# Row-combine step of the inverse transform: reversed sine slots and one DVE instruction covering both halves of a row group

A Trainium2 kernel in raw Bass, reviewed for correctness before it was run.

## The reference

~~~python
import numpy as np
import jax
import jax.numpy as jnp
def _softmax(x, axis=-1):
    return jax.nn.softmax(x, axis=axis)
def _gelu(x):
    return jax.nn.gelu(x, approximate=True)
def _silu(x):
    return jax.nn.silu(x)
def _sigmoid(x):
    return jax.nn.sigmoid(x)
def _layernorm(x, axis=-1, eps=1e-5):
    m = jnp.mean(x, axis=axis, keepdims=True)
    v = jnp.var(x, axis=axis, keepdims=True)
    return (x - m) / jnp.sqrt(v + eps)
def _scatter_add(tgt, idx, src, axis=0):
    return tgt.at[idx].add(src)
def _segment_sum(src, seg, n):
    return jax.ops.segment_sum(src, seg, n)
kernel_name = 'mk_conv_seq_d1_conv_nhwc768_a81cee'
def setup_inputs(seed: int = 0):
    np.random.seed(seed)
    _w = jnp.asarray
    def _rec_inputs():
        import jax
        import jax.numpy as jnp
        _gk = jax.random.key(seed)
        x = -4.65e-05 + 0.9999 * jax.random.normal(jax.random.fold_in(_gk, 1), (4, 128, 128, 768), jnp.float32)
        return x
    x = _rec_inputs()
    def _L0_conv_setup():
        import jax, jax.numpy as jnp
        import numpy as np
        B, H, W, C = (4, 128, 128, 768)
        NUM_BLOCKS = 8
        BLOCK = C // NUM_BLOCKS
        HSF = 1
        SCALE = 0.02
        LAMBD = 0.01
        HARD_FRAC = 1.0
        def softshrink(v, lambd):
            return jnp.where(v > lambd, v - lambd, jnp.where(v < -lambd, v + lambd, 0.0))
        key = jax.random.key(seed)
        ks = jax.random.split(key, 5)
        return {'x': jax.random.normal(ks[0], (B, H, W, C), dtype=jnp.float32), 'w1': SCALE * jax.random.normal(ks[1], (2, NUM_BLOCKS, BLOCK, BLOCK * HSF), dtype=jnp.float32), 'b1': SCALE * jax.random.normal(ks[2], (2, NUM_BLOCKS, BLOCK * HSF), dtype=jnp.float32), 'w2': SCALE * jax.random.normal(ks[3], (2, NUM_BLOCKS, BLOCK * HSF, BLOCK), dtype=jnp.float32), 'b2': SCALE * jax.random.normal(ks[4], (2, NUM_BLOCKS, BLOCK), dtype=jnp.float32)}
    _L0_conv_all = _L0_conv_setup()
    _L0_conv_in = {k: v for k, v in _L0_conv_all.items() if k in ('w1', 'b1', 'w2', 'b2', )}
    del _L0_conv_all
    return {
        "x": x,
        "L0_conv_w1": _L0_conv_in["w1"],
        "L0_conv_b1": _L0_conv_in["b1"],
        "L0_conv_w2": _L0_conv_in["w2"],
        "L0_conv_b2": _L0_conv_in["b2"],
    }
def reference(x, L0_conv_w1, L0_conv_b1, L0_conv_w2, L0_conv_b2):
    import jax
    import jax.numpy as jnp
    def _L0_conv_ref(x, w1, b1, w2, b2):
        import jax, jax.numpy as jnp
        import numpy as np
        B, H, W, C = (4, 128, 128, 768)
        NUM_BLOCKS = 8
        BLOCK = C // NUM_BLOCKS
        HSF = 1
        SCALE = 0.02
        LAMBD = 0.01
        HARD_FRAC = 1.0
        def softshrink(v, lambd):
            return jnp.where(v > lambd, v - lambd, jnp.where(v < -lambd, v + lambd, 0.0))
        bias = x
        dtype = x.dtype
        xf = jnp.fft.rfft2(x.astype(jnp.float32), axes=(1, 2), norm='ortho')
        b, h, wf, c = xf.shape
        xf = xf.reshape(b, h, wf, NUM_BLOCKS, BLOCK)
        total_modes = H * W // 2 + 1
        kept = min(int(total_modes * HARD_FRAC), wf)
        xr = jnp.real(xf[:, :, :kept])
        xi = jnp.imag(xf[:, :, :kept])
        o1r = jax.nn.relu(jnp.einsum('bhwni,nio->bhwno', xr, w1[0]) - jnp.einsum('bhwni,nio->bhwno', xi, w1[1]) + b1[0])
        o1i = jax.nn.relu(jnp.einsum('bhwni,nio->bhwno', xi, w1[0]) + jnp.einsum('bhwni,nio->bhwno', xr, w1[1]) + b1[1])
        o2r = jnp.einsum('bhwno,noi->bhwni', o1r, w2[0]) - jnp.einsum('bhwno,noi->bhwni', o1i, w2[1]) + b2[0]
        o2i = jnp.einsum('bhwno,noi->bhwni', o1i, w2[0]) + jnp.einsum('bhwno,noi->bhwni', o1r, w2[1]) + b2[1]
        o2r = softshrink(o2r, LAMBD)
        o2i = softshrink(o2i, LAMBD)
        if kept < wf:
            pad = [(0, 0), (0, 0), (0, wf - kept), (0, 0), (0, 0)]
            o2r = jnp.pad(o2r, pad)
            o2i = jnp.pad(o2i, pad)
        xc = (o2r + 1j * o2i).reshape(b, h, wf, c)
        out = jnp.fft.irfft2(xc, s=(H, W), axes=(1, 2), norm='ortho').astype(dtype)
        return out + bias
    def _gn(v, G=32, eps=1e-5):
        B_, H_, W_, C_ = v.shape
        g = v.reshape(B_, H_, W_, G, C_ // G)
        m = jnp.mean(g, axis=(1, 2, 4), keepdims=True)
        s = jnp.var(g, axis=(1, 2, 4), keepdims=True)
        return ((g - m) / jnp.sqrt(s + eps)).reshape(v.shape)
    def _ln_c(v, eps=1e-6):
        m = jnp.mean(v, axis=-1, keepdims=True)
        s = jnp.var(v, axis=-1, keepdims=True)
        return (v - m) / jnp.sqrt(s + eps)
    def _ln_t(v, eps=1e-5):
        m = jnp.mean(v, axis=-1, keepdims=True)
        s = jnp.var(v, axis=-1, keepdims=True)
        return (v - m) / jnp.sqrt(s + eps)
    def _to_tokens(v):
        B_, H_, W_, C_ = v.shape
        return v.reshape(B_, H_ * W_, C_)
    def _from_tokens(t, like):
        return t.reshape(like.shape)
    x = _L0_conv_ref(x, L0_conv_w1, L0_conv_b1, L0_conv_w2, L0_conv_b2)
    return x
_drawn_inputs = setup_inputs
def setup_inputs(seed=0):
    import zlib
    import numpy as np
    out = dict(_drawn_inputs(seed))
    spreads = {}
    factors = {'L0_conv_b1': 8.0}
    for name, (base, spread) in spreads.items():
        noise = np.random.default_rng([zlib.crc32(name.encode()), seed]).standard_normal(out[name].shape)
        drawn = base * np.exp(spread * noise) if base else spread * noise
        out[name] = jnp.asarray(drawn.astype(out[name].dtype))
    for name, factor in factors.items():
        out[name] = (out[name] * factor).astype(out[name].dtype)
    return out
~~~

## The kernel before

This version passed the check below.

Parts that the change does not touch are left out, as marked.

~~~python
from contextlib import ExitStack
import concourse.bass as bass
from concourse import mybir
ACT = mybir.ActivationFunctionType
ALU = mybir.AluOpType
F32 = mybir.dt.float32
F32R = mybir.dt.float32r
B, H, W, C = 4, 128, 128, 768
NB = 8
CB = C // NB
LAMBD = 0.01
HC = H // 2 + 1
HS = H // 2 - 1
HALF = 64
KW = W // 2 + 1
PAIRS = 2
STEPS = B * NB // PAIRS
BIG = 128
SMALL = 2 * CB - BIG
CUT = BIG - CB
CG = 4
LINE_SIZES = [CG] * 22 + [3, 2, 2, 1]
LINE_GROUPS = [(sum(LINE_SIZES[:i]), n) for i, n in enumerate(LINE_SIZES)]
NG = len(LINE_GROUPS)
assert sum(LINE_SIZES) == CB and NG % 2 == 0
RING = 5
def packer_a(g):
    return "act" if g < RING + 2 or g % 3 != 1 else "dve"
def mover(stage, g):
    if stage == 0:
        return "act" if g < 4 or g % 4 == 2 else "dve"
    return "dve" if g >= 21 and g % 2 else "act"
def upto(owner, g, who):
    return sum(owner(i) == who for i in range(g + 1))
PACKED_A = {who: upto(packer_a, NG - 1, who) for who in ("act", "dve")}
MOVED = {who: [upto(lambda g, s=s: mover(s, g), NG - 1, who) for s in (0, 1)] for who in ("act", "dve")}
GROUP_PAIRS = [[(k, 64 - k) for k in ks] for ks in
               [(1, 2, 3, 4), (0, 5, 6, 7)] + [range(k, k + 4) for k in range(8, 28, 4)] + [(28, 29), (30, 31)]]
GROUP_PAIRS.append([(32, None)])
NU = len(GROUP_PAIRS)
EDGES = 1
PARTS = [(u, h) for u in range(NU) for h in range(-(-len(GROUP_PAIRS[u]) // 2))]
NP = len(PARTS)
EARLY = RING * CG
FOLD_ROWS = 10
FOLDS = -(-HALF // FOLD_ROWS)
FOLD_IN = {1: (0, 1), 2: (2,), 3: (3,), 4: (4,), 5: (5,), 6: (6,)}
HG = 5
NF = HC // HG
AREA = 60 * H + 28 * CB
FIRST_LINES = 22
STORE_AFTER = (1, 3, 5, 7, 9, 11, 12)
LOAD_ROWS = 16
PIECES = HALF // LOAD_ROWS
STORE_OF_PIECE = (1, 3, 5, 6)
LOAD_AFTER = {2: 0, 4: 1, 6: 2}
COLS = {}
_at = 0
for _name, _n in (("fwd_w", W), ("fwd_w_odd", W), ("fwd_h", H), ("inv_h", H), ("inv_w_even", HALF), ("inv_w_odd", HALF),
                  ("merge_even", H), ("merge_odd", H)):
    COLS[_name] = (_at, _at + _n)
    _at += _n
TABLE = _at
FWD = 2 * W
MIX = {}
_at = 0
for _name, _n in (("w1_small_small", 2 * SMALL), ("w1_big", 2 * CB), ("w2_big", 2 * CB), ("w1_small_big", BIG),
                  ("w2_small", 2 * CB), ("b1", 2), ("b2", 2 * CB)):
    MIX[_name] = (_at, _at + _n)
    _at += _n
MIXED = _at
def transform_table():
    import numpy as np
    def cos(a, b):
        k = np.outer(a, b) % 128
        v = np.cos(2 * np.pi * k / 128)
        v[(k == 32) | (k == 96)] = 0.0
        return v
    def sin(a, b):
        return cos(a, b) * 0 + np.where(np.outer(a, b) % 64 == 0, 0.0, np.sin(2 * np.pi * (np.outer(a, b) % 128) / 128))
    n = np.concatenate([np.arange(0, 128, 2), np.arange(1, 128, 2)])
    kw = np.arange(1, 64)
    slot_kw = np.concatenate([np.arange(1, 32), [32], 64 - np.arange(1, 32)])
    kh = np.concatenate([np.arange(0, 65), -np.arange(1, 64)])
    fwd_w = np.zeros((128, 128))
    fwd_w[:, 0] = 1.0
    fwd_w[:, 1] = 1.0 - 2.0 * (n % 2)
    fwd_w[:, 2::2] = cos(n, slot_kw)
    fwd_w[:, 3::2] = -sin(n, slot_kw)
    fwd_w_odd = np.zeros((128, 128))
    fwd_w_odd[:, 0:2] = -fwd_w[:, 0:2]
    fwd_w_odd[:, 2::2] = fwd_w[:, 3::2]
    fwd_w_odd[:, 3::2] = -fwd_w[:, 2::2]
    half = np.arange(0, 65)
    fwd_h = np.zeros((128, 128))
    fwd_h[0:63] = cos(kw, kh)
    fwd_h[63] = 0.5 - (kh % 2)
    fwd_h[64:127] = sin(kw[::-1], kh)
    fwd_h[127] = 0.5
    inv_h = np.concatenate([cos(kh, half), sin(kh, kw)], 1)
    k = np.arange(1, 32)
    even, odd = n[:64], n[64:]
    inv_even, inv_odd = np.zeros((128, 64)), np.zeros((128, 64))
    for t, w in (("even", even), ("odd", odd)):
        c, d = 2.0 * cos(k, w), 2.0 * sin(k, w)
        c32, d32 = 2.0 * cos([32], w)[0], 2.0 * sin([32], w)[0]
        if t == "even":
            inv_even[0], inv_even[1:32], inv_even[32], inv_even[33:64] = 1.0, c, c32, -d
            inv_odd[64], inv_odd[65:96], inv_odd[96], inv_odd[97:128] = -1.0, -c, -c32, -d
        else:
            inv_even[64], inv_even[65:96], inv_even[96], inv_even[97:128] = 1.0, -d, -d32, c
            inv_odd[0], inv_odd[1:32], inv_odd[32], inv_odd[33:64] = -1.0, -d, -d32, -c
    flip = (kh[:, None] == -kh[None, :]) | ((kh[:, None] + kh[None, :]) == 128)
    eye = np.eye(128)
    merge_even = (eye + flip) / 2
    merge_odd = (eye - flip) / 2
    return np.concatenate([fwd_w / 128, fwd_w_odd / 128, fwd_h, inv_h, inv_even / 128, inv_odd / 128,
                           merge_even, merge_odd], 1).astype(np.float32)
def mixing_layout(w1, b1, w2, b2):
    import numpy as np
    w1, b1, w2, b2 = (np.asarray(a, dtype=np.float32) for a in (w1, b1, w2, b2))
    out = np.zeros((NB, 128, MIXED), np.float32)
    def part(name):
        a, b = MIX[name]
        return out[:, :, a:b]
    for name, w in (("w1_big", w1), ("w2_big", w2)):
        o = part(name)
        o[:, 0:CB, 0:CB], o[:, 0:CB, CB:] = w[0], w[1]
        o[:, CB:, 0:CB], o[:, CB:, CB:] = w[1][:, 0:CUT], w[0][:, 0:CUT]
    for lo in (0, SMALL):
        rows = slice(lo, lo + SMALL)
        o = part("w1_small_big")
        o[:, rows, 0:CB], o[:, rows, CB:] = w1[1][:, CUT:], w1[0][:, CUT:, 0:CUT]
        o = part("w2_small")
        o[:, rows, 0:CB], o[:, rows, CB:] = w2[1][:, CUT:], w2[0][:, CUT:]
        part("w1_small_small")[:, rows, rows] = w1[0][:, CUT:, CUT:]
        part("b1")[:, rows, 1] = b1[1][:, CUT:]
    part("b1")[:, 0:CB, 0], part("b1")[:, CB:, 0] = b1[0], b1[1][:, 0:CUT]
    part("b2")[:] = np.concatenate([b2[0], b2[1]], 1)[:, None, :]
    return out
def build(nc, x, mix, table, out):
    with ExitStack() as ctx:
        def sb(name, shape, dt=F32):
            return ctx.enter_context(nc.sbuf_tensor(name, shape, dt))
        def sem(name):
            return ctx.enter_context(nc.semaphore(name))
        def base():
            return -(-nc.sbuf_base // 32) * 32
        def over(name, shape, dt, at, words):
            return nc.alloc_sbuf_tensor_at(name, shape, dt, offset=at + 4 * words)
        area = base()
        sb("area", [128, AREA])
        zbig = [over(f"zbig{j}", [128, 8 * H], F32, area, 8 * H * j) for j in range(2)]
        zhi = over("zhi", [128, 8 * H], F32R, area, 16 * H)
        zlo = over("zlo", [128, 8 * H], F32R, area, 24 * H)
        zsmall_hi = [over(f"zsmall_hi{j}", [128, 4 * H], F32R, area, (32 + 4 * j) * H) for j in range(2)]
        zsmall_lo = [over(f"zsmall_lo{j}", [128, 4 * H], F32R, area, (40 + 4 * j) * H) for j in range(2)]
        hbig = over("hbig", [128, 8 * H], F32, area, 48 * H)
        hsmall = over("hsmall", [128, 4 * H], F32, area, 56 * H)
        biased = [over(f"biased{j}", [128, 8 * CB], F32, area, 60 * H + 8 * CB * j) for j in range(2)]
        clamped = over("clamped", [128, 8 * CB], F32, area, 60 * H + 16 * CB)
        edge = over("edge", [128, 2, 2 * CB], F32, area, 60 * H + 24 * CB)
        ucopy = [over(f"ucopy{g}", [128, HG, CB], F32, area, AREA - (NF - g) * HG * CB) for g in range(NF)]
        tab = sb("tab", [128, TABLE])
        xs = [sb(f"x{p}", [W, H, CB]) for p in range(PAIRS)]
        ydg = sb("ydg", [128, 128, CB])
        yedge = sb("yedge", [128, 4, CB])
        row0 = sb("row0", [128, CB])
        wts = sb("wts", [128, MIXED])
        w1hi = sb("w1hi", [128, 3 * BIG], F32R)
        w1lo = sb("w1lo", [128, 3 * BIG], F32R)
        rings = sb("rings", [128, RING * CG, 128])
        ring = [rings[:, j * CG:(j + 1) * CG, :] for j in range(RING)]
        ps = ctx.enter_context(nc.psum_tensor("ps", [128, 8, 512], F32))
        fwd_loaded = sem("fwd_loaded")
        table_loaded = sem("table_loaded")
        cleared = sem("cleared")
        x_loaded = [[sem(f"x_loaded{p}_{i}") for i in range(PIECES)] for p in range(PAIRS)]
        stored = [[sem(f"stored{p}_{i}") for i in range(PIECES)] for p in range(PAIRS)]
        weights_loaded = sem("weights_loaded")
        signs_set = sem("signs_set")
        row0_done = sem("row0_done")
        row0_copied = sem("row0_copied")
        row0_moved = sem("row0_moved")
        pair_sums = sem("pair_sums")
        pairs_folded = sem("pairs_folded")
        line_packed_act = sem("line_packed_act")
        line_packed_dve = sem("line_packed_dve")
        line_done = sem("line_done")
        line_act = sem("line_act")
        line_dve = sem("line_dve")
        edges_copied = sem("edges_copied")
        zbig_done = sem("zbig_done")
        zsmall_done = sem("zsmall_done")
        zbig_ready = sem("zbig_ready")
        zsmall_hi_ready = sem("zsmall_hi_ready")
        zsmall_ready = sem("zsmall_ready")
        small_mixed = sem("small_mixed")
# ... lines 199 to 220 left out
        v_done = sem("v_done")
        uv_ready = sem("uv_ready")
        y_plus = sem("y_plus")
        batch_ready = [sem(f"batch_ready{i}") for i in range(len(STORE_AFTER))]
# ... lines 225 to 237 left out
        Z_BANK, BIG_BANK, SMALL_BANK, OUT_BANK = 0, 1, 3, 4
        E_BANK = OUT_BANK + 1
        ROW0_BANK = 2
        FIRST_BANK = 5
        def line_bank(stage, g):
            return (g + FIRST_BANK) % 8 if stage == 0 else g % 8
        def row_bank(g):
            return 2 * ((g + 1) % 4)
        def lines_before(q, stage, g):
# ... lines 247 to 275 left out
        def group_slots(g):
            c, n = LINE_GROUPS[g]
            return slice(c, c + n), ring[g % RING][:, 0:n, :]
        def spectrum(kw):
            if kw in (0, KW - 1):
                return yedge, (0 if kw == 0 else 2)
# ... lines 282 to 307 left out
        def odd_rows(g):
            return max(HG * g, 1), min(HG * g + HG, H // 2)
        def mirror(t, a, b):
            return t[:, H - a:H - b:-1, :]
        with nc.Block() as block:
            @block.sync
            def _(sp):
                sp.dma_start(tab[:, 0:FWD], table[:, 0:FWD]).then_inc(fwd_loaded, 16)
                def load_piece(n, b, p, i):
                    src = x[bass.ds(b, 1), :, :, bass.ds(n * CB, CB)].rearrange("o h (m t) c -> (o t) m h c", t=2)
                    a, e = i * LOAD_ROWS, (i + 1) * LOAD_ROWS
                    for lo, hi in ((a, e + (e == HALF)), (H + 1 - e, H + 1 - max(a, 1))):
                        for t in range(2):
                            sp.dma_start(xs[p][t * HALF:(t + 1) * HALF, lo:hi, :],
                                         src[t, :, lo:hi, :]).then_inc(x_loaded[p][i], 16)
                def load_x(n, b, p):
                    for i in range(PIECES):
# ... lines 325 to 333 left out
                def load_weights(n):
                    sp.dma_start(wts[:], mix[bass.ds(n, 1)].rearrange("o p c -> (o p) c")).then_inc(weights_loaded, 16)
                load_x(0, 0, 0)
                sp.dma_start(tab[:, FWD:TABLE], table[:, FWD:TABLE]).then_inc(table_loaded, 16)
# ... lines 338 to 369 left out
            def _(pe):
                def forward_lines(q, p):
                    pe.wait_ge(uv_ready, NF * q + NF - 3)
                    for g in range(NG):
                        bank = line_bank(0, g)
                        if g > 7:
                            wait_moved(pe, q, 0, g - 8)
                        elif g % 2 and g < 7:
                            pe.wait_ge(uv_ready, NF * q + NF - 3 + (g + 1) // 2)
                        who = packer_a(g)
                        pe.wait_ge(line_pack_sems[who], PACKED_A[who] * q + upto(packer_a, g, who))
# ... lines 381 to 425 left out
                def fwd_small(q, u):
                    if u > 1:
                        pe.wait_ge(zbig_ready, NP * q + last_part(u))
                    for k, pair in enumerate(GROUP_PAIRS[u]):
                        for i, kw in enumerate(pair):
                            if kw is not None:
                                t, s = spectrum(kw)
                                mm = pe.matmul(ps[i * SMALL:(i + 1) * SMALL, z_bank(u, "small"), k * H:(k + 1) * H],
                                               t[:, s + 1, CUT:CB], mat("fwd_h"), start=True, stop=True)
                    mm.then_inc(zsmall_done, 1)
                def mix1_whole(q, u):
# ... lines 437 to 441 left out
                    for i in range(halves(u)):
                        cols = slice(i * n, (i + 1) * n)
                        o = ps[:, BIG_BANK + i, 0:n]
                        pe.matmul(o, w1_parts(w1lo)[1], zhi[:, cols], start=True, stop=False)
                        pe.matmul(o, w1_parts(w1hi)[1], zhi[:, cols], start=False, stop=False)
                    if u:
                        pe.wait_ge(hsmall_ready, NU * q + u)
                    pe.wait_ge(zlo_ready, NU * q + u + 1)
                    pe.wait_ge(zsmall_ready, NU * q + u + 1)
                    for i in range(halves(u)):
                        cols = slice(i * n, (i + 1) * n)
                        mm = pe.matmul(ps[:, BIG_BANK + i, 0:n], w1_parts(w1hi)[1], zlo[:, cols], start=False, stop=False)
                    mm.then_inc(split_read, 1)
                    r = small_rows(u)
                    o = ps[0:r, SMALL_BANK, 0:n]
                    hi, lo = (w1_parts(w)[0][0:r, 0:r] for w in (w1hi, w1lo))
                    zh, zl = (z[u % 2][0:r, 0:n] for z in (zsmall_hi, zsmall_lo))
                    pe.matmul(o, lo, zh, start=True, stop=False)
                    pe.matmul(o, hi, zh, start=False, stop=False)
                    pe.matmul(o, hi, zl, start=False, stop=False)
                def mix1_columns(q, u):
                    n = len(evens(u)) * H
                    for i in range(halves(u)):
                        mm = pe.matmul(ps[i * SMALL:(i + 1) * SMALL, SMALL_BANK, 0:n],
                                       mix_part("w1_big")[:, BIG:2 * CB], zbig[u % 2][:, i * n:(i + 1) * n],
                                       start=False, stop=True)
                    mm.then_inc(small_mixed, 1)
                def mix1_rows(q, u):
                    n = len(evens(u)) * H
                    hi, lo = w1_parts(w1hi)[2], w1_parts(w1lo)[2]
                    zh, zl = zsmall_hi[u % 2], zsmall_lo[u % 2]
                    for w, z, stop in ((lo, zh, False), (hi, zh, False), (hi, zl, True)):
                        for i in range(halves(u)):
                            half = slice(i * SMALL, (i + 1) * SMALL)
                            mm = pe.matmul(ps[:, BIG_BANK + i, 0:n], w[half], z[half, 0:n], start=False, stop=stop)
                    mm.then_inc(big_mixed, 1)
                def mix2_outputs(u, h):
                    for k in range(len(part_pairs(u, h))):
                        for i in range(halves(u)):
                            yield (ps[:, out_banks(u, h).start + i, k * 2 * CB:(k + 1) * 2 * CB], 2 * h + k, i, k == 0)
                def mix2_whole(q, u):
                    pe.wait_ge(hbig_ready, NU * q + u + 1)
                    n = len(evens(u))
                    for h in range(-(-n // 2)):
                        if set_before(u, h):
                            pe.wait_ge(bias_done, NP * q + set_before(u, h))
                        for o, pair, i, first in mix2_outputs(u, h):
                            k = i * n + pair
                            mm = pe.matmul(o, hbig[:, k * H:(k + 1) * H], mix_part("w2_big"),
                                           start=first, stop=False, skip_group_check=True)
                    mm.then_inc(hbig_read, 1)
                def mix2_rows(q, u):
                    pe.wait_ge(hsmall_ready, NU * q + u + 1)
                    for h in range(-(-len(evens(u)) // 2)):
                        for o, pair, i, _ in mix2_outputs(u, h):
                            half = slice(i * SMALL, (i + 1) * SMALL)
                            mm = pe.matmul(o, hsmall[half, pair * H:(pair + 1) * H], mix_part("w2_small")[half],
                                           start=False, stop=True, skip_group_check=True)
                        mm.then_inc(mix2_done, 1)
                def merge(q):
                    pe.wait_ge(shrunk, NP * q + part_at(EDGES, 0))
                    pe.wait_ge(bias_done, NP * q + part_at(NU - 3, 0))
                    o = ps[:, E_BANK, 0:2 * CB].rearrange("p (k c) -> p k c", k=2)
                    pe.matmul(o, mat("merge_even"), edge[:, :, 0:CB], start=True, stop=False)
                    pe.matmul(o, mat("merge_odd"), edge[:, :, CB:2 * CB], start=False, stop=True).then_inc(merge_done, 1)
                def keep_warm(q, n):
                    pe.wait_ge(zsmall_ready, NU * q + NU)
                    for i in range(n):
                        pe.matmul(ps[:, Z_BANK, 0:H], mat("inv_h"), mat("fwd_h"), start=True, stop=True)
                def quarters(g, cols):
                    a, b = odd_rows(g)
                    top, low = slice(0, HALF), slice(HALF, W)
                    v, u = (ps[:, row_bank(g) + i, 0:n * CB].rearrange("p (h c) -> p h c", c=CB)[:, :, cols]
                            for i, n in ((1, b - a), (0, HG)))
                    yv, yu = ydg[:, HC + a - 1:HC + b - 1, cols], ydg[:, HG * g:HG * g + HG, cols]
                    even, odd = mat("inv_w_even"), mat("inv_w_odd")
                    pe.matmul(v[low], odd[top], yv[top], start=True, stop=True)
                    mv = pe.matmul(v[top], odd[low], yv[low], start=True, stop=True)
                    pe.matmul(u[top], even[top], yu[top], start=True, stop=True)
                    mu = pe.matmul(u[low], even[low], yu[low], start=True, stop=True)
                    return mv, mu
                def rows(q, g):
                    if g >= 4:
                        pe.wait_ge(uv_ready, NF * q + NF + g - 3)
                        pe.sem_inc(row_banks_free, 1)
                    mv, mu = quarters(g, slice(0, CB))
                    mv.then_inc(v_done, 1)
                    mu.then_inc(u_done, 1)
                def first_rows(q):
                    c = LINE_GROUPS[FIRST_LINES][0]
                    lines_moved(q, 1, FIRST_LINES - 1)
                    pe.sem_inc(row_banks_free, 1)
                    quarters(0, slice(0, c))
                    lines_moved(q, 1)
                    pe.sem_inc(row_banks_free, 1)
                    mv, mu = quarters(0, slice(c, CB))
                    mv.then_inc(v_done, 1)
                    mu.then_inc(u_done, 1)
                def to_inverse(q, t, p):
                    forward_lines(q, p)
                    pe.wait_ge(table_loaded, 16)
                    lines_moved(q, 0)
                    pe.wait_ge(row0_moved, 32 * (q + 1))
                    for it in range(NU):
                        fwd_big(q, it, 0)
                        if it == 1 and p == 0:
                            pe.wait_ge(signs_set, t + 1)
                            pe.wait_ge(w1lo_ready, t + 1)
# ... lines 550 to 571 left out
                def step(t, last):
                    for p in range(PAIRS):
                        q = t * PAIRS + p
                        keep_warm(q, 4)
                        transform_row0(q + 1, 1 - p)
                        inverse_lines(q)
                        first_rows(q)
                        for g in range(1, NF):
                            rows(q, g)
                        if not (last and p == PAIRS - 1):
                            to_inverse(q + 1, t + p, 1 - p)
                pe.wait_ge(fwd_loaded, 16)
# ... lines 584 to 590 left out
            def _(act):
# ... lines 592 to 608 left out
                def copy_row0(q):
                    act.wait_ge(row0_done, q + 1)
                    act.copy(row0[:], ps[:, ROW0_BANK, 0:CB]).then_inc(row0_copied, 1)
                def move_row0(q):
                    act.wait_ge(row0_copied, q + 1)
                    act.dma_start(ydg[127:128, :, :], row0[:]).then_inc(row0_moved, 16)
                    act.dma_start(yedge[127:128, 0:4:2, :],
                                  row0[0:2]).then_inc(row0_moved, 16)
                def copy_big(q, u, h):
                    if u == 0 and h == 0:
                        wait_batch(act, q - 1, NF - 1)
                    act.wait_ge(zbig_done, NP * q + part_at(u, h))
                    if u >= 2:
                        act.wait_ge(big_mixed, NU * q + u - 1)
                    k, n, m = len(part_pairs(u, h)) * H, len(evens(u)) * H, halves(u)
                    dst = zbig[u % 2][:, 0:m * n].rearrange("p (i n) -> p i n", i=m)[:, :, 2 * h * H:2 * h * H + k]
                    act.copy(dst, ps[:, z_bank(u, h), 0:m * k].rearrange("p (i n) -> p i n", i=m)).then_inc(zbig_ready, 1)
                def round_big(q, u):
                    act.wait_ge(zbig_ready, NP * q + last_part(u))
# ... lines 628 to 631 left out
                def round_small(q, u):
# ... lines 633 to 636 left out
                    act.copy(zsmall_hi[u % 2][0:r, 0:n],
                             ps[0:r, z_bank(u, "small"), 0:n]).then_inc(zsmall_hi_ready, 1)
                def relu(q, u):
                    n, r, m = len(evens(u)) * H, small_rows(u), halves(u)
# ... lines 641 to 644 left out
                    act.activation(hbig[:, 0:m * n].rearrange("p (i n) -> p i n", i=m),
                                   ps[:, BIG_BANK:BIG_BANK + m, 0:n], ACT.Relu, bias=b1[:, 0:1]).then_inc(hbig_ready, 1)
                    act.wait_ge(small_mixed, NU * q + u + 1)
                    if u:
# ... lines 649 to 651 left out
                def step(t, last):
                    for p in range(PAIRS):
# ... lines 654 to 680 left out
                        act.copy(ydg[:, 0:2, :].rearrange("p k c -> p (k c)"),
                                 ps[:, E_BANK, 0:2 * CB]).then_inc(merged, 1)
                        act.wait_ge(row0_moved, 32 * (q + 1))
                        copy_row0(q + 1)
# ... lines 685 to 687 left out
                        if not (last and p == PAIRS - 1):
                            act.wait_ge(pairs_folded, FOLDS * (q + 2))
                            act.wait_ge(line_done, lines_before(q + 1, 0, 0))
                            for g in range(RING):
                                pack_lines(q + 1, 1 - p, g)
                            act.wait_ge(v_done, NF * q + NF)
                            act.wait_ge(u_done, NF * q + NF)
                            move_row0(q + 1)
                act.wait_ge(cleared, 1)
# ... lines 697 to 705 left out
            def _(dve):
                def fold(q, p, i):
                    a, b = fold_rows(i)
                    xp, xm = xs[p][:, a:b, :], mirror(xs[p], a, b)
                    if i == FOLDS - 1:
                        edges = xs[p][:, 0:HALF + 1:HALF, :]
                        dve.tensor_tensor(edges, edges, edges, ALU.add)
                    dve.tensor_tensor(xp, xp, xm, ALU.add).then_inc(pair_sums, 1)
                    dve.wait_ge(pair_sums, FOLDS * q + i + 1)
                    dve.scalar_tensor_tensor(xm, xm, -2.0, xp, ALU.mult, ALU.add).then_inc(pairs_folded, 1)
                def pack_lines(q, p, g):
                    dve.wait_ge(line_done, lines_before(q, 0, g - RING) + 1)
# ... lines 718 to 723 left out
                def lines(q, p, stage):
                    for g in range(NG):
# ... lines 726 to 728 left out
                        if stage == 0:
                            n = g + RING
                            if n < NG and packer_a(n) == "dve":
                                pack_lines(q, p, n)
                        else:
                            n = g + RING
                            if n < NG:
                                pack(q, n)
                def copy_edges(q):
                    for who in ("act", "dve"):
                        dve.wait_ge(line_sems[who], moved_count(q, 0, NG - 1, who))
                    dve.tensor_copy(yedge[0:HALF, 0:4:2, :], ydg[0:HALF, 0:2, :])
                    dve.tensor_copy(yedge[HALF:127, 1:4:2, :], ydg[HALF:127, 0:2, :]).then_inc(edges_copied, 1)
                def split_weights(t):
                    dve.wait_ge(w1hi_ready, t + 1)
# ... lines 744 to 746 left out
                def remainder(q, u):
# ... lines 748 to 751 left out
                    dve.wait_ge(zsmall_hi_ready, NU * q + u + 1)
                    dve.tensor_tensor(zsmall_lo[u % 2][0:r, 0:n], ps[0:r, z_bank(u, "small"), 0:n],
                                      zsmall_hi[u % 2][0:r, 0:n], ALU.subtract).then_inc(zsmall_ready, 1)
                def shrink(q, u, h):
                    pairs, m = part_pairs(u, h), halves(u)
                    ne, at = len(pairs), part_at(u, h)
                    n = m * ne * 2 * CB
                    v, c = biased[at % 2][:, 0:n], clamped[:, 0:n]
                    def parts(t):
                        return t.rearrange("p (i k c) -> p i k c", i=m, c=2 * CB)
                    d = ps[:, out_banks(u, h), 0:ne * 2 * CB][:, 0:m].rearrange("p i (k c) -> p i k c", c=2 * CB)
                    b2 = mix_part("b2").rearrange("p (i k c) -> p i k c", i=1, k=1).broadcast_to([128, m, ne, 2 * CB])
                    dve.wait_ge(mix2_done, NP * q + at)
                    if at > 1:
                        dve.wait_ge(shrunk, NP * q + at - 1)
                    else:
                        wait_batch(dve, q - 1, NF - 1)
                    dve.tensor_tensor(parts(v), d, b2, ALU.add).then_inc(bias_done, 1)
                    dve.wait_ge(bias_done, NP * q + at)
                    dve.tensor_scalar(c, v, LAMBD, -LAMBD, ALU.min, ALU.max).then_inc(clamp_done, 1)
                    dve.wait_ge(clamp_done, NP * q + at)
                    first = 0
                    if (u, h) == (EDGES, 0):
                        e = parts(c)[:, :, 0, :]
                        dve.tensor_tensor(e, parts(v)[:, :, 0, :], e, ALU.subtract).then_inc(edge_ready, 1)
                        dve.wait_ge(edge_ready, q + 1)
                        halves_of = edge[:].rearrange("p k (r c) -> p k r c", r=2)
                        for r in range(2):
                            pair = e[:, :, r * CB:(r + 1) * CB]
                            dve.tensor_tensor(halves_of[:, r, r, :], pair[:, 0], pair[:, 1], ALU.add)
                            dve.tensor_tensor(halves_of[:, 1 - r, r, :], pair[:, 0], pair[:, 1], ALU.subtract)
                        first = 1
                    k = pairs[first][0]
                    if m == 1:
                        dst = ydg[:, HALF:HALF + 2, :].rearrange("p s c -> p (s c)")
                        dve.tensor_tensor(dst, v, c, ALU.subtract).then_inc(shrunk, 1)
                        dve.wait_ge(shrunk, NP * q + at)
                        dve.tensor_copy(rings[:].rearrange("p c (t m) -> p t c m", t=2)[:, :, 0:EARLY, 32],
                                        ydg[:, HALF:HALF + 2, 0:EARLY]).then_inc(early_packed, 1)
                        return
                    dst = ydg[:].rearrange("p (i s) c -> p i s c", i=2)[:, :, 2 * k:2 * (k + ne - first), :]
                    dst = dst.rearrange("p i (k r) c -> p i k (r c)", r=2)
                    dve.tensor_tensor(dst, parts(v)[:, :, first:ne, :], parts(c)[:, :, first:ne, :],
                                      ALU.subtract).then_inc(shrunk, 1)
                    dve.wait_ge(shrunk, NP * q + at)
                    if at == 1:
                        dve.wait_ge(line_done, lines_before(q, 1, 0))
                    sums, differences = mirror_sums(slice(0, EARLY), rings[:], k, k + ne - first)
                    dve.tensor_tensor(*sums, ALU.add)
                    dve.tensor_tensor(*differences, ALU.subtract).then_inc(early_packed, 1)
                def add_halves(q, p, g):
                    a, b = odd_rows(g)
                    xm = mirror(xs[p], a, b)
                    u, v = (ps[:, row_bank(g) + i, 0:HG * CB].rearrange("p (h c) -> p h c", c=CB) for i in (0, 1))
                    dve.wait_ge(v_done, NF * q + g + 1)
                    dve.scalar_tensor_tensor(xm, xm, 0.5, v[:, 0:b - a, :], ALU.mult, ALU.add)
                    dve.wait_ge(u_done, NF * q + g + 1)
                    lo = a - HG * g
                    for h in (0, HALF):
                        if HG * g <= h < HG * g + HG:
                            dve.scalar_tensor_tensor(xs[p][:, h, :], xs[p][:, h, :], 0.5, u[:, h - HG * g, :],
                                                     ALU.mult, ALU.add)
                    dve.scalar_tensor_tensor(ucopy[g][:, 0:b - a, :], xs[p][:, a:b, :], 0.5, u[:, lo:lo + b - a, :],
                                             ALU.mult, ALU.add).then_inc(uv_ready, 1)
                def wait_loaded(p, times, i):
                    a, b = fold_rows(i)
                    for piece in range(a // LOAD_ROWS, (b - 1) // LOAD_ROWS + 1):
                        dve.wait_ge(x_loaded[p][piece], times * 64)
                def fold_in(q, t, p, it):
                    for i in FOLD_IN[it]:
                        wait_loaded(1 - p, t + 1 + p, i)
                        fold(q + 1, 1 - p, i)
                def to_mixing(q, t, p):
                    lines(q, p, 0)
                    copy_edges(q)
                    if p == 0:
                        split_weights(t)
                    remainder(q, 0)
                    remainder(q, 1)
                def step(t, last):
                    for p in range(PAIRS):
                        q = t * PAIRS + p
                        fold_next = not (last and p == PAIRS - 1)
                        if fold_next:
                            fold_in(q, t, p, 1)
                        else:
                            dve.memset(clamped[0:1, 0:1], 0.0).then_inc(pairs_folded, FOLDS)
                        for it in range(2, NU + 2):
                            if it < NU:
                                remainder(q, it)
                            for h in range(2):
                                if (it - 2, h) in PARTS:
                                    shrink(q, it - 2, h)
                            if it in FOLD_IN and fold_next:
                                fold_in(q, t, p, it)
                        dve.wait_ge(shrunk, NP * q + NP)
                        lines(q, p, 1)
                        for g in range(NF):
                            add_halves(q, p, g)
                        if fold_next:
                            to_mixing(q + 1, t + p, 1 - p)
                dve.memset(yedge[:], 0.0).then_inc(cleared, 1)
                dve.memset(clamped[0:1, 0:1], 0.0).then_inc(uv_ready, NF)
                dve.memset(clamped[0:1, 1:2], 0.0).then_inc(y_plus, NF)
                for i, ready in enumerate(batch_ready):
                    dve.memset(clamped[0:1, 2 + i:3 + i], 0.0).then_inc(ready, 2)
                dve.wait_ge(uv_ready, NF)
                dve.wait_ge(y_plus, NF)
                for ready in batch_ready:
                    dve.wait_ge(ready, 2)
# ... lines 862 to 870 left out
            def _(pool):
                def step(t):
                    for p in range(PAIRS):
                        q = t * PAIRS + p
                        for g in range(NF):
                            a, b = odd_rows(g)
                            u, xm = ucopy[g][:, 0:b - a, :], mirror(xs[p], a, b)
                            pool.wait_ge(uv_ready, NF * q + NF + g + 1)
                            pool.tensor_tensor(xs[p][:, a:b, :], u, xm, ALU.add).then_inc(y_plus, 1)
                            pool.wait_ge(y_plus, NF * q + NF + g + 1)
                            pool.tensor_tensor(xm, u, xm, ALU.subtract).then_inc(batch_ready[batch_of(g)], batch_part(g))
                with pool.Fori(0, STEPS) as t:
                    step(t)
def kernel(x, L0_conv_w1, L0_conv_b1, L0_conv_w2, L0_conv_b2):
    import numpy as np
    import concourse.bacc as bacc
    from concourse.bass_utils import run_bass_kernel_spmd
    nc = bacc.Bacc("TRN2", target_bir_lowering=False, num_devices=1)
    arrays = {"x": x, "mix": mixing_layout(L0_conv_w1, L0_conv_b1, L0_conv_w2, L0_conv_b2),
              "table": transform_table()}
    arrays = {name: np.ascontiguousarray(a) for name, a in arrays.items()}
    args = [nc.dram_tensor(f"in_{name}", a.shape, mybir.dt.from_np(a.dtype), kind="ExternalInput").ap()
            for name, a in arrays.items()]
    out = nc.dram_tensor("out", (B, H, W, C), F32, kind="ExternalOutput").ap()
# ... lines 895 to 898 left out
~~~

## The change

The inverse H transform now emits its sine outputs in descending row order, so the odd part of a row group lies in PSUM in the same ascending order as the mirrored image rows it is added to. The even and odd sums then sit at the same column offset of two neighbouring banks. One `scalar_tensor_tensor` per group replaces two: it reads both row ranges of `xs[p]` and both banks, and writes the even half to `ucopy[g]` and the odd half back into `xs[p]`. The two-block output is expressed through `whole`, an SBUF view that spans the scratch area and both image buffers.

~~~diff
--- before.py
+++ after.py
@@ -96,9 +96,9 @@
     fwd_h[0:63] = cos(kw, kh)
     fwd_h[63] = 0.5 - (kh % 2)
     fwd_h[64:127] = sin(kw[::-1], kh)
     fwd_h[127] = 0.5
-    inv_h = np.concatenate([cos(kh, half), sin(kh, kw)], 1)
+    inv_h = np.concatenate([cos(kh, half), sin(kh, kw[::-1])], 1)
     k = np.arange(1, 32)
     even, odd = n[:64], n[64:]
     inv_even, inv_odd = np.zeros((128, 64)), np.zeros((128, 64))
     for t, w in (("even", even), ("odd", odd)):
@@ -159,11 +159,17 @@
         hsmall = over("hsmall", [128, 4 * H], F32, area, 56 * H)
         biased = [over(f"biased{j}", [128, 8 * CB], F32, area, 60 * H + 8 * CB * j) for j in range(2)]
         clamped = over("clamped", [128, 8 * CB], F32, area, 60 * H + 16 * CB)
         edge = over("edge", [128, 2, 2 * CB], F32, area, 60 * H + 24 * CB)
-        ucopy = [over(f"ucopy{g}", [128, HG, CB], F32, area, AREA - (NF - g) * HG * CB) for g in range(NF)]
+        ucopy_at = [AREA - (NF - g) * HG * CB for g in range(NF)]
+        ucopy = [over(f"ucopy{g}", [128, HG, CB], F32, area, at) for g, at in enumerate(ucopy_at)]
         tab = sb("tab", [128, TABLE])
-        xs = [sb(f"x{p}", [W, H, CB]) for p in range(PAIRS)]
+        x_at, xs = [], []
+        for p in range(PAIRS):
+            x_at.append((base() - area) // 4)
+            xs.append(sb(f"x{p}", [W, H, CB]))
+        WORDS = x_at[-1] + H * CB
+        whole = over("whole", [128, WORDS], F32, area, 0)
         ydg = sb("ydg", [128, 128, CB])
         yedge = sb("yedge", [128, 4, CB])
         row0 = sb("row0", [128, CB])
         wts = sb("wts", [128, MIXED])
@@ -510,11 +516,12 @@
                         pe.matmul(ps[:, Z_BANK, 0:H], mat("inv_h"), mat("fwd_h"), start=True, stop=True)
                 def quarters(g, cols):
                     a, b = odd_rows(g)
                     top, low = slice(0, HALF), slice(HALF, W)
-                    v, u = (ps[:, row_bank(g) + i, 0:n * CB].rearrange("p (h c) -> p h c", c=CB)[:, :, cols]
-                            for i, n in ((1, b - a), (0, HG)))
-                    yv, yu = ydg[:, HC + a - 1:HC + b - 1, cols], ydg[:, HG * g:HG * g + HG, cols]
+                    v, u = (ps[:, row_bank(g) + i, lo * CB:HG * CB].rearrange("p (h c) -> p h c", c=CB)[:, :, cols]
+                            for i, lo in ((1, HG - (b - a) if g == 0 else 0), (0, 0)))
+                    v = v[:, 0:b - a]
+                    yv, yu = ydg[:, HC + HALF - b:HC + HALF - a, cols], ydg[:, HG * g:HG * g + HG, cols]
                     even, odd = mat("inv_w_even"), mat("inv_w_odd")
                     pe.matmul(v[low], odd[top], yv[top], start=True, stop=True)
                     mv = pe.matmul(v[top], odd[low], yv[low], start=True, stop=True)
                     pe.matmul(u[top], even[top], yu[top], start=True, stop=True)
@@ -800,20 +807,22 @@
                     dve.tensor_tensor(*sums, ALU.add)
                     dve.tensor_tensor(*differences, ALU.subtract).then_inc(early_packed, 1)
                 def add_halves(q, p, g):
                     a, b = odd_rows(g)
-                    xm = mirror(xs[p], a, b)
-                    u, v = (ps[:, row_bank(g) + i, 0:HG * CB].rearrange("p (h c) -> p h c", c=CB) for i in (0, 1))
+                    lo, n = a - HG * g, (b - a) * CB
+                    u = ps[:, row_bank(g), 0:HG * CB].rearrange("p (h c) -> p h c", c=CB)
                     dve.wait_ge(v_done, NF * q + g + 1)
-                    dve.scalar_tensor_tensor(xm, xm, 0.5, v[:, 0:b - a, :], ALU.mult, ALU.add)
                     dve.wait_ge(u_done, NF * q + g + 1)
-                    lo = a - HG * g
                     for h in (0, HALF):
                         if HG * g <= h < HG * g + HG:
                             dve.scalar_tensor_tensor(xs[p][:, h, :], xs[p][:, h, :], 0.5, u[:, h - HG * g, :],
                                                      ALU.mult, ALU.add)
-                    dve.scalar_tensor_tensor(ucopy[g][:, 0:b - a, :], xs[p][:, a:b, :], 0.5, u[:, lo:lo + b - a, :],
-                                             ALU.mult, ALU.add).then_inc(uv_ready, 1)
+                    both = xs[p][:, a:H - b + 2:H - b + 1 - a, :]
+                    both = bass.AP(both.tensor, both.offset, [both.ap[0], both.ap[1], [1, n]])
+                    sums = ps[:, row_bank(g):row_bank(g) + 2, lo * CB:lo * CB + n]
+                    halves_to = bass.AP(whole, ucopy_at[g],
+                                        [[WORDS, 128], [x_at[p] + (H - b + 1) * CB - ucopy_at[g], 2], [1, n]])
+                    dve.scalar_tensor_tensor(halves_to, both, 0.5, sums, ALU.mult, ALU.add).then_inc(uv_ready, 1)
                 def wait_loaded(p, times, i):
                     a, b = fold_rows(i)
                     for piece in range(a // LOAD_ROWS, (b - 1) // LOAD_ROWS + 1):
                         dve.wait_ge(x_loaded[p][piece], times * 64)
~~~

## The check

The check is the build for the chip, then a run in the instruction-level simulator with its race detector on. The run must end, and the outputs must be finite and agree with the reference within bounds. The ways it can end:

A. it passes
B. a data race: two accesses to the same memory (SBUF, PSUM or DRAM) that nothing orders, a PSUM bank conflict among them
C. a semaphore race: a wait that different increments can meet, or an increment or clear that is not ordered with a wait and can change what the wait sees
D. deadlock or hang: instructions wait on each other for ever, whether the build finds the cycle, the simulator stops, or the run times out
E. NaN or inf turns up in an output or on the way
F. wrong values: finite, but they differ from the reference by more than the check allows
G. a read of memory that was never written or still holds another tile's data, or an access out of bounds
H. the build refuses the kernel: no space, an operand or instruction that the hardware rules do not allow, or a check of the builder such as low-precision accumulation
I. the chip stops the program with an error

## The review, before the run

**Row order.** `sin(kh, kw[::-1])` puts row r at slot 65 + 63 − r = 128 − r. `quarters` reads `ydg[:, HC + HALF - b:HC + HALF - a, cols]`, which is slots 129−b to 128−a, so PSUM row j holds image row b−1−j.
- Group 0 (a=1, b=5) reads slots 124–127, which are rows 4..1.
- Group 12 (60, 64) reads slots 65–68, which are rows 63..60.
- The second block of `both` starts at row H−b+1, so its row j is H−(b−1−j), the mirror of that image row. The signs agree.
- The Pool code still pairs `u` with `mirror(xs[p], a, b)`, and `mirror` is unchanged.
- No other reader of the sine slots is visible. `keep_warm` uses `inv_h` only as filler.

**PSUM offsets.** For g=0, `v` begins at column CB and has four rows; `u` has five rows from column 0. `sums` reads `lo * CB:lo * CB + n` = 96:480 in both banks, which is u rows 1–4 and all of v. For g=12 it reads 0:384, which is u rows 60–63 and v's four rows. Row 0 and row 64 are taken separately from `u[:, h - HG * g, :]`. Every column read was written. `first_rows` covers columns 0:88 and 88:96 of the same view, and no accumulation crosses the two calls.

**Input pattern.** `a:H - b + 2:H - b + 1 - a` gives exactly two indices: 1 and 124 for g=0, 60 and 65 for g=12. Replacing the last dimension by `[1, n]` stays inside the row: 124·96 + 384 = 12288.

**Output pattern, the least trusted place.** `area` is 10368 words and `tab` is 896, so `x_at` is 11264 and 23552, and `WORDS` is 35840.
- The first block lands at `ucopy_at[g]`, the second at `x_at[p] + (H - b + 1) * CB`.
- The largest step is p=1, g=0: 23552 + 11904 − 4128 = 31328. This is below the 16-bit limit in the Trainium skill's SBUF page.
- Dim 0 steps `WORDS`, exactly one row of `whole`, and the pattern ends inside that row.
- This relies on `nc.sbuf_base` tracking allocations. `base()` is called immediately before the `sb` of `area` and of each `x{p}`, and their sizes are multiples of 32 bytes, so prediction and placement agree.

**In-place update.** The second output block has the same addresses and element order as the second input block. The first output block is in the scratch area, away from `xs`. `scalar_tensor_tensor` has two tensor inputs, and the skill's VectorE page reserves the split-order two-port mode for single-source operations. Only one input is in PSUM.

**Ordering.** DVE waits on both `v_done` and `u_done` before the merged read. The mirror write therefore moves later than before, never earlier. `uv_ready` still rises once per group, on the instruction that finishes both reads and both writes.
- PE reuses row banks at `NF * q + NF + g - 3`, which means group g−4 is finished.
- `forward_lines` starts in bank 5 after group 9 and takes bank 6 after group 10. Both remain correct.
- Pool waits at `NF * q + NF + g + 1` before touching `ucopy[g]` or the mirrored rows.
- Groups touch disjoint rows, so DVE on g+1 and Pool on g do not meet.
- No semaphore total changes and no wait cycle is added.

**Race detector.** A detector that took a bounding range would see the output cover `tab` and, for p=1, all of `xs[0]`. The earlier passing version already had ACT and DVE moving interleaved channels of `ydg`, which needs exact footprints. Overlapping allocations were also already in use.

**Numerics.** The same fp32 products and sums are formed; only their positions change.

**Remaining doubt.** A build rule could object to the hand-built aliased output or to the partial overlap of output and input. Nothing shown forbids either.

A 86%, B 3%, C 1%, D 1%, E 1%, F 3%, G 1%, H 3%, I 1%

Forecast: A

## The result

The version read memory that it had not written, or went out of bounds.

~~~text
RuntimeError: Attempt to read data for sbuf tensor ucopy0_63 (id: 21) accessed memory that's potentially conflicting with
  - whole_76 (line 150, 
~~~

## The repair

A later version passed the same check. Against the failing version:

~~~diff
--- before.py
+++ after.py
@@ -143,38 +143,35 @@
         def sb(name, shape, dt=F32):
             return ctx.enter_context(nc.sbuf_tensor(name, shape, dt))
         def sem(name):
             return ctx.enter_context(nc.semaphore(name))
         def base():
             return -(-nc.sbuf_base // 32) * 32
         def over(name, shape, dt, at, words):
             return nc.alloc_sbuf_tensor_at(name, shape, dt, offset=at + 4 * words)
         area = base()
-        sb("area", [128, AREA])
+        WORDS = AREA + PAIRS * H * CB
+        x_at = [AREA + p * H * CB for p in range(PAIRS)]
+        ucopy_at = [AREA - (NF - g) * HG * CB for g in range(NF)]
+        whole = sb("whole", [128, WORDS])
+        xs = [whole[:, at:at + H * CB].rearrange("p (h c) -> p h c", c=CB) for at in x_at]
+        ucopy = [whole[:, at:at + HG * CB].rearrange("p (h c) -> p h c", c=CB) for at in ucopy_at]
         zbig = [over(f"zbig{j}", [128, 8 * H], F32, area, 8 * H * j) for j in range(2)]
         zhi = over("zhi", [128, 8 * H], F32R, area, 16 * H)
         zlo = over("zlo", [128, 8 * H], F32R, area, 24 * H)
         zsmall_hi = [over(f"zsmall_hi{j}", [128, 4 * H], F32R, area, (32 + 4 * j) * H) for j in range(2)]
         zsmall_lo = [over(f"zsmall_lo{j}", [128, 4 * H], F32R, area, (40 + 4 * j) * H) for j in range(2)]
         hbig = over("hbig", [128, 8 * H], F32, area, 48 * H)
         hsmall = over("hsmall", [128, 4 * H], F32, area, 56 * H)
         biased = [over(f"biased{j}", [128, 8 * CB], F32, area, 60 * H + 8 * CB * j) for j in range(2)]
         clamped = over("clamped", [128, 8 * CB], F32, area, 60 * H + 16 * CB)
         edge = over("edge", [128, 2, 2 * CB], F32, area, 60 * H + 24 * CB)
-        ucopy_at = [AREA - (NF - g) * HG * CB for g in range(NF)]
-        ucopy = [over(f"ucopy{g}", [128, HG, CB], F32, area, at) for g, at in enumerate(ucopy_at)]
         tab = sb("tab", [128, TABLE])
-        x_at, xs = [], []
-        for p in range(PAIRS):
-            x_at.append((base() - area) // 4)
-            xs.append(sb(f"x{p}", [W, H, CB]))
-        WORDS = x_at[-1] + H * CB
-        whole = over("whole", [128, WORDS], F32, area, 0)
         ydg = sb("ydg", [128, 128, CB])
         yedge = sb("yedge", [128, 4, CB])
         row0 = sb("row0", [128, CB])
         wts = sb("wts", [128, MIXED])
         w1hi = sb("w1hi", [128, 3 * BIG], F32R)
         w1lo = sb("w1lo", [128, 3 * BIG], F32R)
         rings = sb("rings", [128, RING * CG, 128])
         ring = [rings[:, j * CG:(j + 1) * CG, :] for j in range(RING)]
         ps = ctx.enter_context(nc.psum_tensor("ps", [128, 8, 512], F32))
~~~

## Which parts matter

Each of these was run through the same check:

- only the part of the repair at lines 152 to 152 (from `sb("area", [128, AREA])`) of the failing version: was refused by the build ("AssertionError: ran out of SBUF while allocating tensor x1 (dt.float32[128, 128, 96]); need 49152B, have 20320B (base=209024, top=229344) /   line 909, in kernel: build(nc, *args, out) /   line 174, in build: xs.append(sb(f"x{p}", [W, H, CB]))")

## Why

The fault is that one range of SBUF is written through one tensor handle and read through another.

The change makes `whole` a separate allocation placed over the scratch area, the table and both image buffers: `whole = over("whole", [128, WORDS], F32, area, 0)`. The merged DVE instruction writes through it: `halves_to = bass.AP(whole, ucopy_at[g], ...)`. The Pool engine still reads through the old handles: `u, xm = ucopy[g][:, 0:b - a, :], mirror(xs[p], a, b)`. In the code shown, nothing writes through `ucopy[g]` any more.

The order of events can be counted:
- At the start, `dve.memset(...).then_inc(uv_ready, NF)` brings `uv_ready` to 13.
- For q=0, g=0 the Pool waits for `NF * q + NF + g + 1`, which is 14.
- The first `add_halves` writes its two blocks through `whole` and raises the count to 14.
- The Pool then reads `ucopy[0]`, whose bytes were just written under the name `whole`.

The tool says exactly this: a read for `ucopy0_63` touched memory "potentially conflicting with" `whole_76`. Its "line 150" is the `return nc.alloc_sbuf_tensor_at(...)` inside `over`. The list is printed only up to that first name.

Overlap by itself is not refused. In the passing version `ucopy[0]` covers words 4128 to 4608 of the area, inside `zsmall_hi[0]` at 4096 to 4608, and `area` lies under both. There, each visible write to such a buffer goes through that buffer's own handle, ahead of the reads through that handle. This fits a check that compares the reader's handle with the handle that last wrote the bytes, and the new code is the first visible place to break that.

The repair makes `whole` the one real allocation, `whole = sb("whole", [128, WORDS])`, and turns `xs` and `ucopy` into slices of it. The DVE write and the Pool reads then carry the same handle. By this reading both lists are needed: the same Pool instruction also reads `mirror(xs[p], a, b)`, whose rows are the second block of `halves_to`. Converting `ucopy` alone was not run.

Deleting the later definitions of `ucopy_at`, `ucopy`, `x_at`, `xs` and `whole` belongs to the repair as well. The run with only the insertion at line 152 kept them, and the build ran out of SBUF at `x1`. Its `whole` takes 34944 words, or 139776 bytes; the table takes 3584 and `x0` 49152, and `x1` needs 49152 more where 20320 remain. That run ended at the build, so it says nothing about the read check. Had there been space, the old lines would have rebound the names to separate handles (not run).

Moving `tab` behind `whole`, which shifts `x_at` down by 896 words and `WORDS` from 35840 to 34944, follows from the single allocation. It has no part in the complaint as printed. The other `over` buffers stay as overlapping handles, and the repaired version passes with them.

The repair changes no semaphore, no wait and none of the arithmetic in `add_halves`. It therefore gives the data one owner rather than correcting an order or a value. The failing version's addresses look right by calculation, but its output was never compared, so its values are not run.

## On a chip

Probably no harm: the objection concerns tensor names, and the Trainium skill's SBUF page says that an operand is encoded as a start address with steps and counts. By the code's arithmetic the write and the reads meet at the same addresses and are ordered by `uv_ready`. No chip run is shown.

## The review in hindsight

The review traced addresses, order and counts with care, and the repair leaves all of that logic in place. It went wrong in what it drew from the true remark "Overlapping allocations were also already in use." It took the earlier overlaps to be of the same kind as the new one. They were not, as far as the code shows: earlier, each visible write to an overlapping buffer went through the name it was then read under, and the new code writes as `whole` and reads as `ucopy[g]` and `xs[p]`.

Listing writers and readers by handle would have shown the mismatch before any run. After the change `ucopy[g]` has a reader, the Pool line `u, xm = ucopy[g][:, 0:b - a, :], mirror(xs[p], a, b)`, and no visible writer. The code also held an accepted form already: `ring = [rings[:, j * CG:(j + 1) * CG, :] for j in range(RING)]` makes slices of one tensor, not tensors laid over it.

The closing doubt about "the hand-built aliased output" touched the right object, but it was framed as a build rule. Case G, whose wording includes memory that "still holds another tile's data", received 1%.

## What to carry to other kernels

When a change writes through a new alias of existing buffers, list every writer and reader by tensor handle as well as by address. The simulator here refused a read through one handle of bytes written through an overlapping one, even though the wait stood between them and the addresses matched. Where one instruction must span several buffers, allocate one tensor and make the buffers slices of it, and remove the old allocations, since keeping both ran out of SBUF here.
